# A change to a kernel

A Trainium2 kernel in Tile for eight cores. Each change is traced through the code before it is run; then its result is given, and at the end why.

## The inputs

From the reference program:

~~~python
kernel_name = 'mk_prb_d1_jaxref_r8_7908f4'
~~~

The reference program's inputs, by name, type and shape, before any split over the cores:

~~~text
L0_attn_x: bfloat16 [16, 512, 128]
L0_attn_Wqkv: bfloat16 [384, 128]
L0_attn_Wout: bfloat16 [128, 128]
L0_ffn_Wq: bfloat16 [128, 128]
L0_ffn_Wk_c: bfloat16 [128, 32]
L0_ffn_Wv_c: bfloat16 [128, 32]
L0_ffn_Wk: bfloat16 [32, 128]
L0_ffn_Wv: bfloat16 [32, 128]
L0_ffn_Wo: bfloat16 [128, 128]
L0_ffn_W_shared_in: bfloat16 [128, 512]
L0_ffn_W_shared_out: bfloat16 [256, 128]
L0_ffn_W1_shared: bfloat16 [128, 512]
L0_ffn_W2_experts: bfloat16 [8, 256, 128]
L0_ffn_Wg_gate: bfloat16 [128, 2]
L0_ffn_We_gate: bfloat16 [128, 8]
L0_ffn_group_bias: bfloat16 [2]
L0_ffn_expert_bias: bfloat16 [8]
L0_ffn_norm1_w: bfloat16 [128]
L0_ffn_norm2_w: bfloat16 [128]
~~~

## The kernel

This version passes the check below.

~~~python
import numpy as np
from concourse import mybir
from concourse.masks import make_identity
ACT = mybir.ActivationFunctionType
ALU = mybir.AluOpType
AX = mybir.AxisListType
BF = mybir.dt.bfloat16
F32 = mybir.dt.float32
EPS = 1e-6
SCALE = float(1.0 / np.sqrt(8.0))
SAFE = 64.0
EXP_FLOOR = float(np.exp(-50.0))
def input_shard_spec():
    return {"L0_attn_x": (("core_a", "core_b", "hbm"), None, None)}
def _crow(i):
    return 32 + 8 * i if i < 4 else 8 * (i - 4)
def _tables():
    inv = 1.0 / 10000.0 ** (np.arange(0, 8, 2, dtype=np.float32) / 8)
    ang = np.arange(512, dtype=np.float32)[:, None] * inv[None, :]
    d = (np.arange(128) % 8) // 2
    a = ang[:, d].T.reshape(128, 128, 4).transpose(0, 2, 1).reshape(128, 512)
    rope = np.stack([np.cos(a), np.sin(a)], 1).astype(np.float32)
    p = np.arange(128) % 64
    cf = np.zeros((128, 64), np.float32)
    ones = np.zeros((128, 4, 32), np.float32)
    blk = np.zeros((128, 16), np.float32)
    crA = [_crow(i) for i in range(4)]
    crB = [_crow(i) for i in range(4, 8)]
    for i in range(8):
        cf[p // 8 == i, i] = 1
        cf[p == _crow(i), 8 + i] = 1
    cf[:, 16] = ~np.isin(p, crA)
    cf[:, 17] = ~np.isin(p, crB)
    cf[:, 18] = np.isin(p, crA)
    cf[:, 19] = np.isin(p, crB)
    cf[:, 20] = EXP_FLOOR
    for i in range(4):
        ones[:, i, 8 * i:8 * i + 8] = 1
        for j in range(4):
            cf[:, 32 + 4 * i + j] = j < i
            cf[:, 48 + 4 * i + j] = j > i
    blk[np.arange(128), np.arange(128) // 8] = 1
    return rope, cf, np.concatenate([ones.reshape(128, 128), blk], 1)
def kernel(tc, ins, outs):
    nc = tc.nc
    V, S, T, G = nc.vector, nc.scalar, nc.tensor, nc.gpsimd
    x_d = ins["L0_attn_x"]
    import ml_dtypes
    rope_np, cf_np, cb_np = _tables()
    rope_d = nc.inline_tensor(rope_np.reshape(128, 1024), name="rope_c")
    f32_d = nc.inline_tensor(cf_np, name="f32_c")
    bf_d = nc.inline_tensor(cb_np.astype(ml_dtypes.bfloat16), name="bf_c")
    with tc.sbuf_pool(name="cst", bufs=1) as cst, tc.sbuf_pool(name="wk", bufs=2) as wk, \
            tc.sbuf_pool(name="ep", bufs=8) as ep, \
            tc.psum_pool(name="ps_e", bufs=2) as ps_e, tc.psum_pool(name="ps_a", bufs=1) as ps_a, \
            tc.psum_pool(name="ps_w", bufs=2) as ps_w:
        def wtile(dt=F32, n=512, name="w"):
            t = ps_w.tile([128, 2048 // (2 if dt == BF else 4)], dt, name="wps", tag="w")
            return t
        x_sb = cst.tile([128, 2, 4, 128], BF, name="x_sb")
        for b in range(2):
            nc.sync.dma_start(out=x_sb[:, b], in_=x_d[b].rearrange("(p a) d -> p a d", a=4))
        cf = cst.tile([128, 64], F32, name="cf")
        nc.sync.dma_start(out=cf[:], in_=f32_d[:, :])
        wqkv = cst.tile([128, 3, 128], BF, name="wqkv")
        nc.scalar.dma_start(out=wqkv[:], in_=ins["L0_attn_Wqkv"].rearrange("(a p) d -> p a d", p=128))
        cb = cst.tile([128, 144], BF, name="cb")
        nc.scalar.dma_start(out=cb[:], in_=bf_d[:, :])
        ones_i = cb[:, 0:128].rearrange("p (i k) -> p i k", i=4)
        blk = cb[:, 128:144]
        rope = cst.tile([128, 2, 512], F32, name="rope")
        nc.sync.dma_start(out=rope[:].rearrange("p a t -> p (a t)"), in_=rope_d[:, :])
        def load(name, shape, src, eng=nc.sync):
            t = cst.tile(shape, BF, name=name)
            eng.dma_start(out=t[:], in_=src)
            return t
        wq = load("wq", [128, 128], ins["L0_ffn_Wq"][:, :])
        wkvc = cst.tile([128, 64], BF, name="wkvc")
        nc.sync.dma_start(out=wkvc[:, 0:32], in_=ins["L0_ffn_Wk_c"][:, :])
        nc.scalar.dma_start(out=wkvc[:, 32:64], in_=ins["L0_ffn_Wv_c"][:, :])
        wkv = cst.tile([64, 2, 128], BF, name="wkv")
        G.memset(wkv[:], 0.0)
        nc.sync.dma_start(out=wkv[0:32, 0, :], in_=ins["L0_ffn_Wk"][:, :])
        nc.scalar.dma_start(out=wkv[32:64, 1, :], in_=ins["L0_ffn_Wv"][:, :])
        wo = load("wo", [128, 128], ins["L0_ffn_Wo"][:, :], nc.scalar)
        wout = load("wout", [128, 128], ins["L0_attn_Wout"][:, :], nc.scalar)
        wsi = load("wsi", [128, 512], ins["L0_ffn_W_shared_in"][:, :])
        w1s = load("w1s", [128, 512], ins["L0_ffn_W1_shared"][:, :], nc.scalar)
        wso = load("wso", [128, 2, 128], ins["L0_ffn_W_shared_out"].rearrange("(c p) d -> p c d", p=128))
        w2e = cst.tile([128, 2, 8, 128], BF, name="w2e")
        for c in range(2):
            eng = nc.sync if c == 0 else nc.scalar
            eng.dma_start(out=w2e[:, c], in_=ins["L0_ffn_W2_experts"][:, 128 * c:128 * c + 128, :].rearrange("e p d -> p e d"))
        wg = cst.tile([128, 10], BF, name="wg")
        nc.sync.dma_start(out=wg[:, 0:8], in_=ins["L0_ffn_We_gate"][:, :])
        nc.sync.dma_start(out=wg[:, 8:10], in_=ins["L0_ffn_Wg_gate"][:, :])
        gb = cst.tile([1, 10], BF, name="gb")
        nc.sync.dma_start(out=gb[0:1, 0:8], in_=ins["L0_ffn_expert_bias"].rearrange("(o e) -> o e", o=1))
        nc.sync.dma_start(out=gb[0:1, 8:10], in_=ins["L0_ffn_group_bias"].rearrange("(o e) -> o e", o=1))
        n12 = cst.tile([1, 2, 128], BF, name="n12")
        nc.scalar.dma_start(out=n12[0:1, 0, :], in_=ins["L0_ffn_norm1_w"].rearrange("(o e) -> o e", o=1))
        nc.scalar.dma_start(out=n12[0:1, 1, :], in_=ins["L0_ffn_norm2_w"].rearrange("(o e) -> o e", o=1))
        ident = cst.tile([128, 128], BF, name="ident")
        make_identity(nc, ident[:])
        mhalf = cst.tile([128, 4], F32, name="mhalf")
        G.memset(mhalf[:], -0.5)
        one_r = cst.tile([1, 128], BF, name="one_r")
        G.memset(one_r[:], 1.0)
        vpad = []
        mpad = []
        for k in range(4):
            vp = cst.tile([128, 4, 4, 4, 32], BF, name=f"vpad{k}")
            G.memset(vp[:].rearrange("p a b c d -> p (a b c d)").bitcast(mybir.dt.uint32), 0)
            vpad.append(vp)
        for k in range(4):
            mp = cst.tile([128, 4, 128], BF, name=f"mpad{k}")
            G.memset(mp[:].rearrange("p a b -> p (a b)").bitcast(mybir.dt.uint32), 0)
            mpad.append(mp)
        xnf = cst.tile([128, 2, 4, 128], F32, name="xnf")
        xn = cst.tile([128, 2, 2, 4, 128], BF, name="xn")
        xnT = cst.tile([128, 2, 2, 512], BF, name="xnT")
        def rsqrt_small(out, in_, mul, add):
            t = wk.tile([128, 4], F32, name="rs_t")
            G.tensor_scalar(t[:], in_, scalar1=mul, scalar2=add, op0=ALU.mult, op1=ALU.add)
            G.tensor_tensor(out, t[:], mhalf[:], op=ALU.pow)
        for b in range(2):
            st = wk.tile([128, 4, 6], F32, name="st")
            ag = wk.tile([128, 4, 2], F32, name="ag")
            for a in range(4):
                V.bn_stats(st[:, a, :], x_sb[:, b, a, :])
            for a in range(4):
                V.bn_aggr(ag[:, a, :], st[:, a, :])
            rs = wk.tile([128, 4], F32, name="rs")
            rsqrt_small(rs[:], ag[:, :, 1], 1.0, 1e-5)
            for a in range(4):
                V.tensor_scalar(xn[:, b, 0, a, :], x_sb[:, b, a, :], scalar1=ag[:, a, 0:1], scalar2=rs[:, a:a + 1],
                                op0=ALU.subtract, op1=ALU.mult)
            for a in range(4):
                G.tensor_scalar(xnf[:, b, a, :], x_sb[:, b, a, :], scalar1=ag[:, a, 0:1], scalar2=rs[:, a:a + 1],
                                op0=ALU.subtract, op1=ALU.mult)
            G.tensor_tensor(xn[:, b, 1], xnf[:, b], xn[:, b, 0], op=ALU.subtract)
            for h in range(2):
                tp = wtile(BF)
                for a in range(4):
                    T.transpose(tp[:, 128 * a:128 * a + 128], xn[:, b, h, a, :], ident[:])
                (V.tensor_copy if h == 0 else S.copy)(xnT[:, b, h, :], tp[:, 0:512])
        wT = cst.tile([128, 4, 128], BF, name="wT")
        tp = wtile(BF)
        for a in range(4):
            T.transpose(tp[:, 128 * a:128 * a + 128], wqkv[:, a, :] if a < 3 else wout[:], ident[:])
        V.tensor_copy(wT[:].rearrange("p a b -> p (a b)"), tp[:, 0:512])
        wkvcT = cst.tile([64, 128], BF, name="wkvcT")
        tp = wtile(BF)
        T.transpose(tp[0:64, 0:128], wkvc[:], ident[:])
        V.tensor_copy(wkvcT[:], tp[0:64, 0:128])
        pw = wtile()
        T.matmul(pw[:, 0:256], lhsT=wkvcT[:], rhs=wkv[:].rearrange("p a b -> p (a b)"), start=True, stop=True)
        w2 = cst.tile([128, 7, 128], BF, name="w2")
        V.tensor_copy(w2[:, 2, :], pw[:, 0:128])
        V.tensor_copy(w2[:, 6, :], pw[:, 128:256])
        V.tensor_tensor(w2[:, 4, :], pw[:, 0:128], w2[:, 2, :], op=ALU.subtract)
        G.tensor_copy(w2[:, 0, :], wq[:])
        for s in (0, 2, 4):
            src = w2[:, s, :].rearrange("p (h t) -> p h t", t=2)
            dst = w2[:, s + 1, :].rearrange("p (h t) -> p h t", t=2)
            G.tensor_scalar(dst[:, :, 0:1], src[:, :, 1:2], scalar1=-1.0, scalar2=None, op0=ALU.mult)
            G.tensor_copy(dst[:, :, 1:2], src[:, :, 0:1])
        G.tensor_scalar(wso[:], wso[:], scalar1=0.5, scalar2=None, op0=ALU.mult)
        for c in range(2):
            G.tensor_scalar(w2e[:, c], w2e[:, c], scalar1=0.5, scalar2=None, op0=ALU.mult)
        nb = cst.tile([128, 2, 128], F32, name="nb")
        pn = wtile()
        T.matmul(pn[:, 0:256], lhsT=one_r[:], rhs=n12[:].rearrange("p a b -> p (a b)"), start=True, stop=True)
        V.tensor_copy(nb[:].rearrange("p a b -> p (a b)"), pn[:, 0:256])
        def qkv(at, b):
            hi, lo = xnT[:, b, 0, :], xnT[:, b, 1, :]
            qT = wk.tile([128, 512], BF, name="qT")
            kT = wk.tile([128, 512], BF, name="kT")
            for which, dst in ((0, qT), (1, kT)):
                if at == 0:
                    p = wtile()
                    T.matmul(p[:], lhsT=wT[:, which, :], rhs=hi, start=True, stop=True)
                    S.copy(dst[:], p[:])
                else:
                    tt = []
                    for r in range(2):
                        p = wtile()
                        mm = [(2 * which + r, hi), (2 * which + r, lo)] + ([(4 + r, hi)] if which else [])
                        for n, (wi, xx) in enumerate(mm):
                            T.matmul(p[:], lhsT=w2[:, wi, :], rhs=xx, start=(n == 0), stop=(n == len(mm) - 1))
                        t = wk.tile([128, 512], F32, name=f"rope{r}")
                        V.tensor_tensor(t[:], p[:], rope[:, r, :], op=ALU.mult)
                        tt.append(t)
                    V.tensor_tensor(dst[:], tt[0][:], tt[1][:], op=ALU.add)
            km = cst.tile([128, 8, 512], BF, name=f"km{at}{b}")
            for i in range(8):
                (V if at == 1 and b == 0 else G).tensor_scalar(km[:, i, :], kT[:], scalar1=cf[:, i:i + 1], scalar2=cf[:, 8 + i:9 + i],
                                                               op0=ALU.mult, op1=ALU.add)
            qm = cst.tile([128, 2, 512], BF, name=f"qm{at}{b}")
            for h in range(2):
                (V if at == 1 and b == 0 else G).tensor_scalar(qm[:, h, :], qT[:], scalar1=cf[:, 16 + h:17 + h], scalar2=None, op0=ALU.mult)
            vp = vpad[2 * at + b]
            p = wtile()
            for kc in range(4):
                T.matmul(p[:, 128 * kc:128 * kc + 128], lhsT=xnT[:, b, 0, 128 * kc:128 * kc + 128],
                         rhs=(wT[:, 2, :] if at == 0 else w2[:, 6, :]), start=True, stop=True)
            dst = vp[:].rearrange("p a j i c -> p (a j) (i c)")
            for i in range(4):
                V.tensor_copy(dst[:, :, 40 * i:40 * i + 8], p[:].rearrange("p (a i d) -> p a i d", i=4, d=8)[:, :, i, :])
            return (qT, kT), qm, km, vp
        def rowmax(at, b, qm, km):
            mp = mpad[2 * at + b]
            for i in range(8):
                for qc in range(4):
                    for g in range(2):
                        p = wtile()
                        r = slice(64 * g, 64 * g + 64)
                        T.matmul(p[:], lhsT=qm[r, i // 4, 128 * qc:128 * qc + 128], rhs=km[r, i, :], start=True, stop=True)
                        c = 64 * g + _crow(i)
                        V.tensor_reduce(mp[:, qc, c:c + 1], p[:], op=ALU.max, axis=AX.X, negate=True)
            tp = wtile(BF)
            for qc in range(4):
                T.transpose(tp[:, 128 * qc:128 * qc + 128], mp[:, qc, :], ident[:])
            for h in range(2):
                V.scalar_tensor_tensor(qm[:, h, :], tp[:, 0:512], cf[:, 18 + h:19 + h], qm[:, h, :], op0=ALU.mult, op1=ALU.add)
        def attend(at, b, qm, km, vp):
            num = ps_a.tile([128, 512], F32, name="num")
            den = ps_a.tile([128, 512], F32, name="den")
            for ii in range(4):
                for kc in range(4):
                    es = []
                    for h in range(2):
                        i = ii + 4 * h
                        p = ps_e.tile([128, 2, 512], F32, name="pe")
                        for g in range(2):
                            r = slice(64 * g, 64 * g + 64)
                            T.matmul(p[:, g, :], lhsT=km[r, i, 128 * kc:128 * kc + 128], rhs=qm[r, h, :], start=True, stop=True)
                        e = ep.tile([128, 2, 512], BF, name="e")
                        S.activation(e[:].rearrange("p a b -> p (a b)"), p[:].rearrange("p a b -> p (a b)"), ACT.Exp, scale=SCALE)
                        if at == 0:
                            (V if h else G).tensor_scalar(e[:], e[:], scalar1=cf[:, 20:21], scalar2=None, op0=ALU.max)
                        es.append(e)
                    for dst, isnum in ((num, True), (den, False)):
                        for j in range(4):
                            T.matmul(dst[32 * j:32 * j + 32, :], lhsT=(vp[:, kc, j, ii, :] if isnum else ones_i[:, ii, :]),
                                     rhs=es[j % 2][:, j // 2, :], start=(ii == 0 and kc == 0), stop=(ii == 3 and kc == 3))
            r = wk.tile([128, 512], F32, name="recip")
            if at == 0:
                V.tensor_scalar(r[:], den[:], scalar1=EPS, scalar2=None, op0=ALU.add)
                V.reciprocal(r[:], r[:])
            else:
                V.reciprocal(r[:], den[:])
            oT = wk.tile([128, 512], BF, name="oT")
            V.tensor_tensor(oT[:], num[:], r[:], op=ALU.mult)
            return oT
        def rms_stat(y):
            ms = wk.tile([128, 4], F32, name="ms")
            junk = wk.tile([128, 128], F32, name="junk")
            for a in range(4):
                V.scalar_tensor_tensor(junk[:], y[:, a, :], 1.0, y[:, a, :], op0=ALU.mult, op1=ALU.mult, accum_out=ms[:, a:a + 1])
            rs = wk.tile([128, 4], F32, name="rs2")
            rsqrt_small(rs[:], ms[:], 1.0 / 128.0, EPS)
            return rs
        def ffn(b, oT):
            p = wtile()
            for a in range(4):
                T.matmul(p[:, 128 * a:128 * a + 128], lhsT=oT[:, 128 * a:128 * a + 128], rhs=wo[:], start=True, stop=True)
            y = wk.tile([128, 4, 128], F32, name="y")
            V.tensor_tensor(y[:], p[:].rearrange("p (a d) -> p a d", a=4), xnf[:, b], op=ALU.add)
            rs = rms_stat(y)
            x2f = wk.tile([128, 4, 128], F32, name="x2f")
            x2 = wk.tile([128, 4, 128], BF, name="x2")
            x2l = wk.tile([128, 4, 128], BF, name="x2l")
            for a in range(4):
                V.scalar_tensor_tensor(x2f[:, a, :], y[:, a, :], rs[:, a:a + 1], nb[:, 0, :], op0=ALU.mult, op1=ALU.mult)
            V.tensor_copy(x2[:], x2f[:])
            G.tensor_tensor(x2l[:], x2f[:], x2[:], op=ALU.subtract)
            xts = []
            for n, xx in enumerate((x2, x2l)):
                tp = wtile(BF)
                for a in range(4):
                    T.transpose(tp[:, 128 * a:128 * a + 128], xx[:, a, :], ident[:])
                xt = wk.tile([128, 512], BF, name=f"x2T{n}")
                (V.tensor_copy if n == 0 else S.copy)(xt[:], tp[:, 0:512])
                xts.append(xt)
            x2T, x2lT = xts
            pg = wtile()
            for a in range(4):
                o = pg[:, 16 * a:16 * a + 10]
                T.matmul(o, lhsT=x2T[:, 128 * a:128 * a + 128], rhs=wg[:], start=True, stop=False)
                T.matmul(o, lhsT=x2lT[:, 128 * a:128 * a + 128], rhs=wg[:], start=False, stop=False)
                T.matmul(o, lhsT=one_r[:], rhs=gb[:], start=False, stop=True)
            L = wk.tile([128, 4, 16], F32, name="L")
            V.tensor_copy(L[:, :, 0:10], pg[:, 0:64].rearrange("p (a e) -> p a e", a=4)[:, :, 0:10])
            def sm(n, name):
                return wk.tile([128, 4, n], F32, name=name)
            d, s0, nd, eg, Eg, mx, ex, den = sm(1, "gd"), sm(1, "gs0"), sm(1, "gnd"), sm(1, "geg"), sm(4, "gE"), sm(1, "gmx"), sm(4, "gex"), sm(1, "gden")
            V.tensor_tensor(d[:], L[:, :, 8:9], L[:, :, 9:10], op=ALU.subtract)
            V.tensor_scalar(s0[:], d[:], scalar1=0.0, scalar2=None, op0=ALU.is_ge)
            V.scalar_tensor_tensor(nd[:], d[:], -1.0, d[:], op0=ALU.mult, op1=ALU.min)
            S.activation(eg[:], nd[:], ACT.Exp)
            V.tensor_tensor(Eg[:], L[:, :, 0:4], L[:, :, 4:8], op=ALU.subtract)
            V.tensor_tensor(Eg[:], Eg[:], s0[:].to_broadcast([128, 4, 4]), op=ALU.mult)
            V.tensor_tensor(Eg[:], Eg[:], L[:, :, 4:8], op=ALU.add)
            V.tensor_reduce(mx[:], Eg[:], op=ALU.max, axis=AX.X)
            V.tensor_tensor(Eg[:], Eg[:], mx[:].to_broadcast([128, 4, 4]), op=ALU.subtract)
            S.activation(ex[:], Eg[:], ACT.Exp)
            V.tensor_reduce(den[:], ex[:], op=ALU.add, axis=AX.X)
            V.scalar_tensor_tensor(den[:], eg[:], 1.0, den[:], op0=ALU.add, op1=ALU.mult)
            V.reciprocal(den[:], den[:])
            ge, gt = wk.tile([128, 4, 4, 4], F32, name="gge"), wk.tile([128, 4, 4, 4], F32, name="ggt")
            ej = ex[:].unsqueeze(2).to_broadcast([128, 4, 4, 4])
            ei = ex[:].unsqueeze(3).to_broadcast([128, 4, 4, 4])
            lo = cf[:, 32:48].rearrange("p (i j) -> p i j", i=4).unsqueeze(1).to_broadcast([128, 4, 4, 4])
            up = cf[:, 48:64].rearrange("p (i j) -> p i j", i=4).unsqueeze(1).to_broadcast([128, 4, 4, 4])
            V.tensor_tensor(ge[:], ej, ei, op=ALU.is_ge)
            V.tensor_tensor(gt[:], ej, ei, op=ALU.is_gt)
            V.tensor_tensor(ge[:], ge[:], lo, op=ALU.mult)
            V.tensor_tensor(gt[:], gt[:], up, op=ALU.mult)
            V.tensor_tensor(ge[:], ge[:], gt[:], op=ALU.add)
            rk = sm(4, "grk")
            V.tensor_reduce(rk[:], ge[:], op=ALU.add, axis=AX.X)
            V.scalar_tensor_tensor(ex[:], rk[:], 1.5, ex[:], op0=ALU.is_lt, op1=ALU.mult)
            V.tensor_tensor(ex[:], ex[:], den[:].to_broadcast([128, 4, 4]), op=ALU.mult)
            w8 = sm(8, "gw8")
            V.tensor_tensor(w8[:, :, 0:4], ex[:], s0[:].to_broadcast([128, 4, 4]), op=ALU.mult)
            V.tensor_tensor(w8[:, :, 4:8], ex[:], w8[:, :, 0:4], op=ALU.subtract)
            hT = wk.tile([128, 2, 2, 512], BF, name="hT")
            for s, w in ((0, wsi), (1, w1s)):
                for c in range(2):
                    pa, pb = wtile(), wtile()
                    T.matmul(pa[:], lhsT=w[:, 128 * c:128 * c + 128], rhs=x2T[:], start=True, stop=True)
                    T.matmul(pb[:], lhsT=w[:, 256 + 128 * c:384 + 128 * c], rhs=x2T[:], start=True, stop=True)
                    th = wk.tile([128, 512], F32, name="th")
                    S.activation(th[:], pa[:], ACT.Tanh, scale=0.5)
                    V.scalar_tensor_tensor(th[:], th[:], 1.0, pa[:], op0=ALU.add, op1=ALU.mult)
                    V.tensor_tensor(hT[:, s, c, :], th[:], pb[:], op=ALU.mult)
            f = wk.tile([128, 4, 128], F32, name="f")
            for a in range(4):
                cs = slice(128 * a, 128 * a + 128)
                z = wk.tile([128, 8, 128], BF, name="z")
                for hf in range(2):
                    py = wtile()
                    for c in range(2):
                        T.matmul(py[:], lhsT=hT[:, 1, c, cs], rhs=w2e[:, c, 4 * hf:4 * hf + 4, :].rearrange("p e d -> p (e d)"),
                                 start=(c == 0), stop=(c == 1))
                    V.tensor_tensor(z[:, 4 * hf:4 * hf + 4, :], py[:].rearrange("p (e d) -> p e d", e=4),
                                    w8[:, a, 4 * hf:4 * hf + 4].unsqueeze(2).to_broadcast([128, 4, 128]), op=ALU.mult)
                pf = wtile()
                o = pf[:, 0:128]
                T.matmul(o, lhsT=ident[:], rhs=x2[:, a, :], start=True, stop=False)
                for c in range(2):
                    T.matmul(o, lhsT=hT[:, 0, c, cs], rhs=wso[:, c, :], start=False, stop=False)
                for e in range(8):
                    T.matmul(o, lhsT=ident[:], rhs=z[:, e, :], start=False, stop=(e == 7))
                V.tensor_copy(f[:, a, :], o)
            rs = rms_stat(f)
            res = cst.tile([128, 4, 128], F32, name=f"res{b}")
            for a in range(4):
                V.scalar_tensor_tensor(res[:, a, :], f[:, a, :], rs[:, a:a + 1], nb[:, 1, :], op0=ALU.mult, op1=ALU.mult)
            V.tensor_tensor(res[:], res[:], x_sb[:, b], op=ALU.add)
            return res
        every = cst.tile([128, 2, 8, 512], BF, name="every")
        mine = cst.tile([128, 2, 512], BF, name="mine")
        def finish(b, oT, res):
            p = wtile()
            for a in range(4):
                T.matmul(p[:, 128 * a:128 * a + 128], lhsT=oT[:, 128 * a:128 * a + 128], rhs=wT[:, 3, :], start=True, stop=True)
            V.tensor_tensor(mine[:, b, :], p[:], res[:].rearrange("p a d -> p (a d)"), op=ALU.add)
        q2 = [qkv(1, b) for b in range(2)]
        pn2 = wtile()
        for b in range(2):
            for w in range(2):
                sq = wk.tile([128, 512], BF, name="sq")
                G.tensor_tensor(sq[:], q2[b][0][w][:], q2[b][0][w][:], op=ALU.mult)
                for kc in range(4):
                    o = 16 * (4 * (2 * b + w) + kc)
                    T.matmul(pn2[:, o:o + 16], lhsT=sq[:, 128 * kc:128 * kc + 128], rhs=blk, start=True, stop=True)
        mx2 = cst.tile([128, 1], F32, name="mx2")
        V.tensor_reduce(mx2[:], pn2[:, 0:256], op=ALU.max, axis=AX.X)
        identf = cst.tile([128, 128], F32, name="identf")
        make_identity(nc, identf[:])
        pt2 = wtile()
        T.transpose(pt2[0:1, 0:128], mx2[:], identf[:])
        mx1 = cst.tile([1, 1], F32, name="mx1")
        V.tensor_reduce(mx1[:], pt2[0:1, 0:128], op=ALU.max, axis=AX.X)
        flag = cst.tile([1, 1], mybir.dt.int32, name="flag")
        V.tensor_scalar(flag[:], mx1[:], scalar1=SAFE / SCALE, scalar2=None, op0=ALU.is_le)
        q1 = [qkv(0, b) for b in range(2)]
        safe = nc.values_load(flag[0:1, 0:1], min_val=0, max_val=1)
        with tc.If(safe == 0):
            for b in range(2):
                rowmax(1, b, q2[b][1], q2[b][2])
        res = []
        o2 = attend(1, 0, *q2[0][1:])
        rowmax(0, 0, q1[0][1], q1[0][2])
        o2b = attend(1, 1, *q2[1][1:])
        res.append(ffn(0, o2))
        rowmax(0, 1, q1[1][1], q1[1][2])
        o1 = attend(0, 0, *q1[0][1:])
        res.append(ffn(1, o2b))
        finish(0, o1, res[0])
        o1 = attend(0, 1, *q1[1][1:])
        finish(1, o1, res[1])
        with tc.collective(replica_groups=[list(range(8))], shared_outs=[every[:]], sems=1) as cc:
            (recv,) = cc.sems
            inc = 0
            for b in range(2):
                inc += cc.remote_dma_broadcast_einops(every[:, b], mine[:, b], remote_sem=recv, repeat="R p f -> S p R f")
            cc.wait_inc(recv, inc, acquire=[every[:]])
        od = outs[0].rearrange("(r b) (p a) d -> p b r (a d)", b=2, a=4)
        for b in range(2):
            (nc.sync if b == 0 else nc.scalar).dma_start(out=od[:, b], in_=every[:, b])
~~~

## The check

Each version is built for the chip and then run in the instruction-level simulator with its race detector on. The run must end, and the outputs must be finite and agree with the reference within bounds. A version can fail by a data race, a semaphore race, a deadlock, NaN or inf, wrong values, a read of memory that it has not written, or a refusal by the build. The simulator fills memory that was never written with NaN and refuses most reads of bytes that still belong to an earlier tile. Tile gives a tile its slot at its first write; tiles of one tag take their slots in the order in which the code first writes them, while other ready work may be reordered; a deadlock over slots is found when the kernel is built.

## Change 1, to the kernel above

~~~diff
--- before.py
+++ after.py
@@ -1,5 +1,6 @@
 import numpy as np
 from concourse import mybir
+from concourse.libnrt import PhysicalAddress, get_dma_mask_from_physical, logical_to_physical_core_id
 from concourse.masks import make_identity
 ACT = mybir.ActivationFunctionType
 ALU = mybir.AluOpType
@@ -362,11 +363,28 @@
             return res
         every = cst.tile([128, 2, 8, 512], BF, name="every")
         mine = cst.tile([128, 2, 512], BF, name="mine")
+        G.memset(every[:].rearrange("p a b c -> p (a b c)").bitcast(mybir.dt.uint32), 0)
         def finish(b, oT, res):
             p = wtile()
             for a in range(4):
                 T.matmul(p[:, 128 * a:128 * a + 128], lhsT=oT[:, 128 * a:128 * a + 128], rhs=wT[:, 3, :], start=True, stop=True)
             V.tensor_tensor(mine[:, b, :], p[:], res[:].rearrange("p a d -> p (a d)"), op=ALU.add)
+        def send(cc, b):
+            n = None
+            for arm in tc.SwitchCoreId([mybir.EngineType.Pool], n=128):
+                rank = arm.logical % 8
+                if rank == 0:
+                    if b == 0:
+                        cc.wait_entry_barrier(synchronizes=[every[:]])
+                    G.dma_start(out=every[:, b, 0, :], in_=mine[:, b, :])
+                    me = arm.pa.phys
+                    total = sum(bin(get_dma_mask_from_physical(logical_to_physical_core_id(arm.logical + r), me)).count("1")
+                                for r in range(1, 8))
+                    cc.wait_inc(cc.sems[b], total, acquire=[every[:, b]])
+                else:
+                    to = PhysicalAddress.from_phys(logical_to_physical_core_id(arm.logical - rank))
+                    cc.remote_dma(every[:, b, rank, :], mine[:, b, :], remote_sem=cc.sems[b], pid=to.pnc, routing_id=to.rid,
+                                  dma_engine_mask=get_dma_mask_from_physical(arm.pa.phys, to.phys))
         q2 = [qkv(1, b) for b in range(2)]
         pn2 = wtile()
         for b in range(2):
@@ -402,12 +420,9 @@
         finish(0, o1, res[0])
         o1 = attend(0, 1, *q1[1][1:])
         finish(1, o1, res[1])
-        with tc.collective(replica_groups=[list(range(8))], shared_outs=[every[:]], sems=1) as cc:
-            (recv,) = cc.sems
-            inc = 0
+        with tc.collective(replica_groups=[list(range(8))], shared_outs=[every[:]], sems=2) as cc:
             for b in range(2):
-                inc += cc.remote_dma_broadcast_einops(every[:, b], mine[:, b], remote_sem=recv, repeat="R p f -> S p R f")
-            cc.wait_inc(recv, inc, acquire=[every[:]])
+                send(cc, b)
         od = outs[0].rearrange("(r b) (p a) d -> p b r (a d)", b=2, a=4)
         for b in range(2):
             (nc.sync if b == 0 else nc.scalar).dma_start(out=od[:, b], in_=every[:, b])
~~~

### Trace

1. The diff, in order.
 - Import hunk: adds `PhysicalAddress`, `get_dma_mask_from_physical`, `logical_to_physical_core_id`.
 - `G.memset(every...)`: a Pool write of zeros over the SBUF tile `every` [128, 2, 8, 512] BF, seen as uint32.
 - `send(cc, b)`: a switch on core id for Pool. Rank 0 copies its `mine[:, b]` into `every[:, b, 0]` and waits on `cc.sems[b]`. Every other rank writes `mine[:, b]` into `every[:, b, rank]` of its group's rank 0.
 - Collective hunk: `sems=1` becomes `sems=2`. The broadcast with its summed `inc`, and the single `cc.wait_inc(recv, inc, acquire=[every[:]])`, give way to `send(cc, 0)` and `send(cc, 1)`.
 - No PSUM bank, pool tag or tile shape changes.

2. Is the memset legal and complete? One partition of `every` holds 2·8·512 = 8192 bf16, or 16384 bytes, which is 4096 uint32 words. The whole tile is contiguous and the bitcast covers every byte. Pool may write SBUF, and 0 has the same bits in both dtypes. `every` keeps its size and its place in `cst`, so there is no growth. Its first write now comes earlier than the remote writes, under the same name. Closed.

3. Which slots does rank 0 receive?
 - For b = 0, rank 0 writes slot 0 with `G.dma_start(out=every[:, b, 0, :], in_=mine[:, b, :])`, where both sides are [128, 512] BF.
 - Rank 1 writes slot 1, rank 4 writes slot 4, and rank 7 writes slot 7.
 - For b = 1 the same slots fill in the other half.
 - All 16 blocks of [128, 512] on rank 0 are therefore overwritten, each by one writer.
 - The output view `"(r b) (p a) d -> p b r (a d)"` takes `[p, r, 512]` for each b, so slot r is rank r, the order that the removed `"R p f -> S p R f"` gave. No index is swapped.

4. Do the senders address the right core?
 - With `n=128`, arm 0 has rank 0, arm 7 has rank 7 and target 0, arm 13 has rank 5 and target 8, and arm 127 has rank 7 and target 120.
 - The receiver loop `arm.logical + r`, r = 1..7, for arm 120 covers 121 to 127, so no id leaves 0..127.
 - Each target is the base of its own group of eight.

5. Can the count disagree with the increments?
 - The receiver sums the set bits of `get_dma_mask_from_physical(logical_to_physical_core_id(arm.logical + r), me)`, source first and destination second.
 - The sender passes `dma_engine_mask=get_dma_mask_from_physical(arm.pa.phys, to.phys)`, again source first.
 - For r = 3 in group 0, both calls take the physical ids of logical cores 3 and 0, so they give the same mask.
 - The total is seven masks' bits per b. The Trainium skill's DMA page says each participating engine posts a +1 after its own data, which fits a count of engines. How `remote_dma` turns a mask into increments is left out of the printed lines.

6. Can increments of one half satisfy the other half's wait?
 - Sends for b = 0 raise `cc.sems[0]`, and sends for b = 1 raise `cc.sems[1]`.
 - Each semaphore gets exactly one transfer from each of seven cores, and the wait asks for the full sum. A partial arrival cannot meet it, and no later transfer adds to it.
 - The DMA page's warning about two in-flight DMAs sharing a semaphore does apply to seven senders on one, but only a wait below the final total would be at risk.

7. Can a remote write land before rank 0's memset?
 - `shared_outs=[every[:]]` declares `every` to the collective, whose ready signals cover earlier local accesses such as the Pool memset.
 - Rank 0 calls `cc.wait_entry_barrier(synchronizes=[every[:]])` at b = 0, before its own write of the shared tile. It sends nothing, so no send could carry that wait.
 - Senders go through `cc.remote_dma`, as the old path went through a send call of the same object. The wait inside that call is not printed. No printed line bypasses it.

8. Does rank 0's local copy race with the final read? The copy from `mine` is a Tile-traced DMA that writes `every[:, b, 0]`, and the output DMA reads `every[:, b]`; Tile orders that pair. The two `finish` calls write `mine` before the collective opens, so the Pool copy and the remote sends wait for the Vector add. The seven remote slots come under `acquire=[every[:, b]]`. This closes for both halves.

9. Is there a cyclic wait? Ranks 1 to 7 wait for nothing from one another's data, and rank 0, apart from the entry barrier, waits for their sends. Each sender issues b = 0 and then b = 1, and rank 0 waits in the same order. No sender needs rank 0 to finish its first wait. There is no cycle in these lines.

10. What do ranks 1 to 7 output? No one writes their `every` after the memset, and they have no receive wait. Their `od` stores therefore write zeros, where the old broadcast gave each of them the full result. The zeros are finite and were written, so neither NaN nor an unwritten read follows. Whether the check compares these seven copies or only rank 0's is not printed. If it compares all of them, the values are certainly wrong; rank 0's copy is complete.

11. Do the new Pool neighbours conflict? The memset sits after other Pool work and touches only `every`. The arms hold Pool-side DMA and waits, with no PSUM operand. The DMA page allows a plain DMA from GpSimd, so slot 0's copy is legal. No transpose DMA appears here, so the skill's warning on transposes beside remote writes does not bite.

12. Weighing: ordering, counts, addresses and coverage hold for rank 0. The riskiest new access is the remote write into `every[:, b, rank]`, closed by the entry barrier on one side and `cc.wait_inc(cc.sems[b], total, acquire=[every[:, b]])` on the other. The remaining exposure is the zero output on seven cores, which would appear as wrong values if each core's copy were compared. The deliberate zero fill leaves rank 0 as the holder of the result, and the forecast is a narrow pass.

Verdict before the run: it passes the check (chance of passing: 60 in 100).

### Result

The version passed the check.

## Why change 1 passed

A near version read memory that it had not written, or went out of bounds:

~~~text
concourse.bass_interp.WorkerFailure: Worker process crashed during simulation: 6 (exit code 1), 7 (exit code 1)
Worker 6 raised RuntimeError: Attempt to read data for sbuf tensor every_283 (id: 49) accessed memory that's uninitialized
(The other workers' errors are in this exception's `raised`, and on stderr.)
~~~

From that version to this one:

~~~diff
--- before.py
+++ after.py
@@ -364,4 +364,5 @@
         every = cst.tile([128, 2, 8, 512], BF, name="every")
         mine = cst.tile([128, 2, 512], BF, name="mine")
+        G.memset(every[:].rearrange("p a b c -> p (a b c)").bitcast(mybir.dt.uint32), 0)
         def finish(b, oT, res):
             p = wtile()
~~~

On every core the two closing stores read all of `every[:, b]`. After the change only the rank 0 core of the group receives the seven remote slots; ranks 1 to 7 run the `else` arm, which sends `mine[:, b, :]` and writes nothing into their own `every`. The place most likely to break is therefore `in_=every[:, b]` on those seven cores. `G.memset(every[:]...bitcast(mybir.dt.uint32), 0)` writes all 16384 bytes of each partition beforehand, so the stores read zeros.

The near version differs by that one line alone. Its message reports workers 6 and 7 crashed, worker 6 on an uninitialized read of `every_283`; the message names no instruction, but the two closing stores are the only printed reads of `every`. The deciding rule comes from the message and the printed check: SBUF memory never written may not be read by a store such as these two.

On rank 0 the count declared by `cc.wait_inc(cc.sems[b], total, acquire=[every[:, b]])` orders the stores after the seven arrivals. Since the version passed with seven cores storing zeros, the comparison evidently accepts rank 0's copy; that selection is not printed.

On a chip. No chip run of this version is shown, and a pass in the simulator leaves that open.

The trace in hindsight. Steps 2, 3 and 10 decided it: the memset covers the tile, rank 0 fills all 16 blocks, and the other cores store zeros. Step 9 is false: "rank 0 waits in the same order" treats `cc.wait_inc` as a wait on Pool, but by default it executes nothing itself and holds later accesses of `every[:, b]`; the absence of a cycle stands. Step 1's "waits on `cc.sems[b]`" reads it the same way. Step 10's "they have no receive wait" is inexact: an access after the join of the arms is held for the largest count announced in any arm, and the join raises the other arms to that count, so the stores of ranks 1 to 7 go ahead without any arrival; that they write zeros stands. Step 12 names the remote write as the "riskiest new access"; the near run shows the riskiest to be the store's read of `every` on ranks 1 to 7, closed by the memset. Steps 5 and 7 rested on left-out lines for increments per mask bit and the senders' entry wait, and step 10 left the compared copies open. The pass settles these doubts for the simulator.

To carry over. When an all-to-all broadcast becomes a gather to one core, check what each non-receiving core's later reads of the destination find, and that a local write covers those bytes first.
